# A change to a kernel

A Trainium2 kernel in raw Bass. Each change is traced through the code before it is run; then its result is given, and at the end why.

## The inputs

From the reference program:

~~~python
kernel_name = 'mk_xattn_ffn_d1_seqx_r4_268c5f'
~~~

The reference program's inputs, by name, type and shape:

~~~text
x: float32 [2, 1024, 256]
ctx_1024: float32 [2, 77, 256]
mask_BxSxS2_bk1: bool [2, 1024, 77]
L0_xattn_Wq: float32 [256, 1024]
L0_xattn_Wk: float32 [256, 1024]
L0_xattn_Wv: float32 [256, 1024]
L0_xattn_Wo: float32 [1024, 256]
L0_xattn_bo: float32 [256]
L0_ffn_w1: float32 [8, 704, 256]
L0_ffn_w2: float32 [8, 256, 704]
L0_ffn_w3: float32 [8, 704, 256]
L0_ffn_new_w1: float32 [1, 704, 256]
L0_ffn_new_w2: float32 [1, 256, 704]
L0_ffn_new_w3: float32 [1, 704, 256]
L0_ffn_gate_weight: float32 [8, 256]
L0_ffn_new_gate_weight: float32 [1, 256]
L0_ffn_gate_bias: float32 [1]
~~~

## The kernel

This version passes the check below. Parts that the changes do not touch are left out, as marked.

~~~python
# ... lines 1 to 4 stand in the diff
F32, F16, BF16 = mybir.dt.float32, mybir.dt.float16, mybir.dt.bfloat16
I32, U32, U8 = mybir.dt.int32, mybir.dt.uint32, mybir.dt.uint8
ALU = mybir.AluOpType
ACT = mybir.ActivationFunctionType
AX = mybir.AxisListType
P = 128
B, N, D = 2, 1024, 256
T = B * N
J = 77
HEADS, DH = 16, 64
INNER = HEADS * DH
HJ = HEADS * J
HJP = 1280
NCH = HJP // P
PAIRS = HEADS // 2
PJ = 2 * J
KD = D // P
E9 = 9
HID = 704
HC = 6
HB = 2 * HID // P
HCUT = HID // P * P
NT = T // P
# ... lines 28 to 31 left out
WC = W13C + HC * D
EARLY = 7
SLOTS = 3
# ... lines 35 to 38 left out
QC = WC // 4
SC_H = [6, 6, 4]
LN_EPS = 1e-5
SP_P, SP_B, SP_W = 1024.0, 64.0, 64.0
MASKED = -3.0e38
Z_ONE = 16.635532
C_ID, C_TRI, C_IOTA, C_LT, C_TOK, C_P = 0, 128, 256, 384, 465, 481
C_ALL = 483
def at_least(eng, sem, n):
    if n > 0:
        eng.wait_ge(sem, n)
def build(nc, x, ctxT, mask, wq, wk, wv, wo, bo, wt, gate, gbias, consts, out):
    with ExitStack() as ctx:
        def sb(name, shape, dt):
            return ctx.enter_context(nc.sbuf_tensor(name, shape, dt))
        def sem(name):
            return ctx.enter_context(nc.semaphore(name))
        def sems(name, n):
            return [sem(f"{name}{k}") for k in range(n)]
# ... lines 58 to 61 left out
        idb = sb("idb", [P, P], BF16)
        trib = sb("trib", [P, P], BF16)
        onesb = sb("onesb", [P, P], BF16)
        iota16 = sb("iota16", [P, P], F16)
        bo_b = sb("bo_b", [P, D], F32)
        gb_b = sb("gb_b", [P, E9], F32)
# ... lines 68 to 73 stand in the diff
        idx_all = sb("idx_all", [P, NF], U32)
        cw_all = sb("cw_all", [P, NF], F32)
        eid = sb("eid", [P, NF], I32)
        stage = sb("stage", [P, SLOTS, QC], F32)
        WORK = 37328
        work = sb("work", [P, WORK], mybir.dt.uint8)
        ps = ctx.enter_context(nc.psum_tensor("ps", [P, 8, 512], F32))
        def view(base, off, shape, dt):
            n = int(np.prod(shape)) * mybir.dt.size(dt)
            v = base[:, off:off + n].bitcast(dt)
            names = "abcd"[:len(shape)]
            if len(shape) > 1:
                v = v.rearrange(f"p ({' '.join(names)}) -> p {' '.join(names)}", **dict(zip(names[1:], shape[1:])))
            return v, off + n
# ... lines 88 to 97 left out
        a_hi, o = lview(o, [KD, B, HJ], F16)
        a_lo, o = lview(o, [KD, B, HJ], F16)
# ... lines 100 to 104 left out
        b_hi, o = lview(o, [B, NCH, D], F16)
# ... lines 106 to 109 left out
        assert o <= v1_end, (o, v1_end)
        o = 0
        ebuf1, o = view(work, o, [HJP], F32)
# ... lines 113 to 119 stand in the diff
        x1b, o = view(work, o, [2, D], F32)
        xn2b, o = view(work, o, [2, D], F32)
        xn2t, o = view(work, o, [KD, P], F32)
        ROUTE = o
        xbuf, o = view(work, o, [2, D], F32)
        xnb, o = view(work, o, [2, D], F32)
# ... lines 126 to 162 left out
        def pview(off, shape, dt):
            n = int(np.prod(shape)) * mybir.dt.size(dt)
            v = pro[:, off // 2:(off + n) // 2].bitcast(dt)
            names = "abcd"[:len(shape)]
            if len(shape) > 1:
                v = v.rearrange(f"p ({' '.join(names)}) -> p {' '.join(names)}", **dict(zip(names[1:], shape[1:])))
            return v, off + n
        o = 0
        wq_sb, o = pview(o, [INNER // P, D], F32)
        wk_sb, o = pview(o, [KD, INNER], F32)
        wv_sb, o = pview(o, [KD, INNER], F32)
# ... lines 174 to 180 stand in the diff
        held = con[:, C_TRI + 4 * NT + 12:C_TRI + 4 * NT + 12 + NF].bitcast(I32)
        assert 4 * NT + 12 + NF <= P
        x_all = w_all[:, 0:NT * D * 2].bitcast(F32).rearrange("p (i d) -> p i d", d=D)
        R = {}
# ... lines 185 to 193 left out
        ]:
            if name == "sel":
                assert o <= ROUTE_MID, (o, ROUTE_MID)
            if name == "slot":
                R["ecmp"], _ = view(work, o, [NF2, E9], F32)
            if name == "u1":
                R["ueq2"], o2 = view(work, o, [2, NT, NF2], F16)
# ... lines 201 to 208 stand in the diff
        stats1, stat1_ok, rstd1 = sem("stats1"), sem("stat1_ok"), sem("rstd1")
        vz_ok, kv_mm, k_ok = (sem(n) for n in ("vz_ok", "kv_mm", "k_ok"))
        v_half = sems("v_half", 2)
        a_mm, a_hi_ok, a_lo_ok = sem("a_mm"), sem("a_hi_ok"), sem("a_lo_ok")
        b_mm, b_hi_ok, b_lo_ok = sem("b_mm"), sem("b_hi_ok"), sem("b_lo_ok")
        w_in = sems("w_in", SLOTS)
        w_sc_ok, w_hi_ok, w_lo_ok = sem("w_sc_ok"), sem("w_hi_ok"), sem("w_lo_ok")
        x_in, xr_in = sems("x_in", 2), sems("xr_in", 2)
        x1_out, xn2_out, xn2_late = sems("x1_out", 2), sems("xn2_out", 2), sems("xn2_late", 2)
        xn_ok, xt_mm, xh_ok, xl_ok, sc_mm = (sem(n) for n in ("xn_ok", "xt_mm", "xh_ok", "xl_ok", "sc_mm"))
        max_ok, sub_ok, exp_ok, sum_ok, rec_ok, norm_ok = (sem(n) for n in (
# ... lines 220 to 223 left out
        rt = sem("rt")
        cut_ok, max8_ok = sem("cut_ok"), sem("max8_ok")
        x0_mm, x0h_ok, x0l_ok = sem("x0_mm"), sem("x0h_ok"), sem("x0l_ok")
        s16_ok, rank_mm, top_ok, sig_ok, v1_ok, u1_ok, v2_ok, map_mm, idx_ok, eid_ok, tab_ok, held_ok = (sem(n) for n in (
            "s16_ok", "rank_mm", "top_ok", "sig_ok", "v1_ok", "u1_ok", "v2_ok", "map_mm", "idx_ok", "eid_ok", "tab_ok", "held_ok"))
        zero_ok, zero_out, clear = sem("zero_ok"), sem("zero_out"), sem("clear")
        g_in, s_out = sems("g_in", 2), sems("s_out", 2)
        fxh_ok, fxl_ok, w13_mm, silu_ok, h_ok = (sem(n) for n in (
            "fxh_ok", "fxl_ok", "w13_mm", "silu_ok", "h_ok"))
        hh_ok, hl_ok, w2_mm, y_ok = (sem(n) for n in ("hh_ok", "hl_ok", "w2_mm", "y_ok"))
# ... lines 234 to 240 stand in the diff
            return 0 <= s - lag < NT
        def cap(n):
            return min(n, NT)
        F_FIRST, F_LAST = -3, NF + 5
        Y_BANKS = (7, 4)
# ... lines 246 to 251 left out
        W_LAST = W_STEP + 2 * EARLY - W_PRE // 2
        def on_w(n):
            return W_STEP <= n < W_LAST
        def w_at(n):
            return W_PRE + 2 * (n - W_STEP)
# ... lines 257 to 263 stand in the diff
            return w_all[:, off:off + QC]
        def stored(eng, i):
            if i < 0:
                return
            if i < K1:
# ... lines 269 to 284 stand in the diff
        def map_of(ph):
            if ph == 0:
                return [ps[:, ID_BANK[0], 0:NF1]] + [ps[:, CW_BANK, v * NF1:(v + 1) * NF1] for v in range(2)]
            return [ps[:, ID_BANK[1], v * NF2:(v + 1) * NF2] for v in range(3)]
        block = ctx.enter_context(nc.Block())
        @block.sync
        def _(sp):
            half = INNER // 2
            sp.dma_start(ctx_sb, ctxT.rearrange("(k p) j -> p k j", p=P)).then_inc(ctx_in, 16)
            for g in range(2):
                sp.dma_start(wk_sb[:, :, g * half:(g + 1) * half],
                             wk[:, g * half:(g + 1) * half].rearrange("(k p) n -> p k n", p=P)).then_inc(wk_in[g], 16)
            x_tiles = x.rearrange("(i p) d -> p i d", p=P)
# ... lines 298 to 303 stand in the diff
                if g == 0:
# ... lines 305 to 316 stand in the diff
            for rows in (slice(T, T + P), slice(T + P, TR)):
                sp.dma_start(acc[rows, :], zero).then_inc(zero_out, 16)
                sp.dma_start(xn2_rows[rows, :], zero).then_inc(zero_out, 16)
# ... lines 320 to 329 stand in the diff
            def load_xr(i):
                at_least(sp, x1_ok, i - 1)
                sp.dma_start(xrb[:, i % 2], xv[i]).then_inc(xr_in[i % 2], 16)
            def store_x1(i):
                sp.wait_ge(x1_ok, i + 1)
                sp.dma_start(acc[i * P:(i + 1) * P, :], x1b[:, i % 2]).then_inc(x1_out[i % 2], 16)
            def store_xn2(i):
                sp.wait_ge(xn2_ok, i + 1)
                landed = xn2_out[i % 2] if i < K1 else xn2_late[i % 2]
                sp.dma_start(xn2_rows[i * P:(i + 1) * P, :], xn2b[:, i % 2]).then_inc(landed, 16)
            def step(n):
                if on(n, -2) and n >= 0:
                    load_x(n + 2)
                if on(n, LAG_X1 + 1):
                    store_x1(n - LAG_X1 - 1)
                if on(n, LAG_G):
                    store_xn2(n - LAG_G)
                if on(n, 1):
                    load_xr(n - 1)
                if n == 1:
                    load_w(W_PRE - 1)
                if W_STEP <= n + 1 < W_LAST:
                    load_w(w_at(n + 1))
                    load_w(w_at(n + 1) + 1)
                if n == W_LAST:
                    load_w(4 * EARLY)
# ... lines 356 to 363 stand in the diff
            store_xn2(NT - 4)
            store_x1(NT - 2)
            store_xn2(NT - 3)
            load_w(4 * EARLY + 3)
            store_x1(NT - 1)
            store_xn2(NT - 2)
            def turn_hidden(t):
                at_least(sp, w2_mm, t - 1)
                sp.wait_ge(hl_ok, t + 1)
                sp.dma_start_transpose(out=ht[:, t % 2], in_=hs[:, t % 2]).then_inc(ht_in[t % 2], 16)
# ... lines 374 to 398 left out
            for k in range(2):
                sp.wait_ge(s_out[k], 16 * (NF // 2))
        @block.tensor
        def _(pe):
            def head_values(w, m, bank):
                for k in range(KD):
# ... lines 405 to 445 stand in the diff
            pe.wait_ge(cpy, 1)
            warm(WARM, WARM_BANK)
            pe.wait_ge(ctx_in, 16)
            for m in range(PAIRS):
# ... lines 450 to 456 stand in the diff
                for k in range(KD):
                    mm = pe.transpose(ps[:, 7, k * P:(k + 1) * P], xnb[:, i % 2, k * P:(k + 1) * P], con[:, C_ID:C_ID + P])
                mm.then_inc(xt_mm, 1)
            def scores(i):
                par, b = i % 2, i // TPB
                pe.wait_ge(xl_ok, i + 1)
                h0 = 0
                for c, nh in enumerate(SC_H):
# ... lines 465 to 469 left out
                    for k in range(KD):
                        for lhs, rhs in ((x_h, a_hi_f), (x_l, a_hi_f), (x_h, a_lo_f)):
                            col = b * HJ + k * B * HJ + h0 * J
                            mm = pe.matmul(dst, lhs[:, par, k, :], rhs[:, col:col + w], start=False,
                                           stop=(k == KD - 1 and rhs is a_lo_f))
                    mm.then_inc(sc_mm, 1)
                    h0 += nh
            def prob_turn(i):
                pe.wait_ge(norm_ok, i + 1)
# ... lines 479 to 484 stand in the diff
                    mm.then_inc(pt_mm, 1)
            def project(i):
                b = i // TPB
                at_least(pe, x1_ok, i)
                for c in range(NCH):
                    if c % 4 == 0:
                        pe.wait_ge(pl_ok, 3 * i + c // 4 + 1)
                    for n, (lhs, rhs) in enumerate(((pt_h, b_hi_f), (pt_l, b_hi_f), (pt_h, b_lo_f))):
                        col = b * (NCH * D) + c * D
                        mm = pe.matmul(ps[:, 6, 0:D], lhs[:, c, :], rhs[:, col:col + D],
                                       start=(c == 0 and n == 0), stop=(c == NCH - 1 and n == 2))
                mm.then_inc(out_mm, 1)
            def gate_turn(i):
# ... lines 498 to 501 left out
                for k in range(KD):
                    mm = pe.transpose(ps[:, 7, k * P:(k + 1) * P], xn2b[:, i % 2, k * P:(k + 1) * P], con[:, C_ID:C_ID + P])
# ... lines 504 to 510 left out
            def ranks(ph):
# ... lines 512 to 517 left out
                for i in range(n):
                    mm = pe.matmul(rank[:, (i + 1) * E9:].rearrange("p (i e) -> p i e", e=E9), onesb[:],
                                   s16[:, i, :].unsqueeze(1).to_broadcast([P, n - i, E9]), start=False, stop=(i == n - 1),
                                   skip_group_check=True)
                mm.then_inc(rank_mm, 1)
            def first_ids():
                for q in range(2 * K1):
                    pe.wait_ge(v1_ok, q // K1 + 1)
                    mm = pe.matmul(map_of(0)[0], vhot1[:, q, :], R["u1"][:, q // K1, q % K1, 0, :],
                                   start=(q == 0), stop=(q == 2 * K1 - 1))
                mm.then_inc(map_mm, 1)
            def first_weights():
                pe.wait_ge(u1_ok, 1)
                for q in range(2 * K1):
                    mm = pe.matmul(ps[:, CW_BANK, 0:2 * NF1], vhot1[:, q, :],
                                   R["u1"][:, q // K1, q % K1, 1:3, :].rearrange("p v t -> p (v t)"),
                                   start=(q == 0), stop=(q == 2 * K1 - 1))
                mm.then_inc(map_mm, 1)
            def second_map():
                for q in range(2 * NT):
                    pe.wait_ge(v2_ok, q // 8 + 1)
                    hot = vhot2a[:, q, :] if q < V2 else vhot2b[:, q - V2, :]
                    mm = pe.matmul(ps[:, ID_BANK[1], 0:3 * NF2], hot, u2[:, q // NT, q % NT].rearrange("p v t -> p (v t)"),
                                   start=(q == 0), stop=(q == 2 * NT - 1))
# ... lines 542 to 558 stand in the diff
                    pe.wait_ge(b_lo_ok, NCH)
                if on(n, 0) and n not in (0, 1):
                    scores(n)
                if n == LAG_G:
                    pe.wait_ge(bc_in, 48)
                if n == NT - 1:
                    gate_logits(n - LAG_G)
                elif on(n, LAG_G):
                    gate_turn(n - LAG_G)
                if on(n, LAG_OUT):
                    project(n - LAG_OUT)
                if on(n, LAG_G) and n != NT - 1:
                    gate_logits(n - LAG_G)
            def first_turn():
                pe.wait_ge(g_in[0], 16)
                pe.wait_ge(pl_ok, 3 * NT)
                for k in range(KD):
                    mm = pe.transpose(ps[:, X0_BANK, k * P:(k + 1) * P], xg[:, 0, k * P:(k + 1) * P], con[:, C_ID:C_ID + P])
                mm.then_inc(x0_mm, 1)
            def drain():
# ... lines 579 to 585 left out
                pe.wait_ge(sub_ok, 3 * NT)
                warm(WARM_IDS, WARM_LATE)
                first_ids()
                gate_logits(NT + 1 - LAG_G)
                warm(WARM_OUT, WARM_LATE)
                project(NT - 1)
                first_turn()
                gate_turn(NT - 3)
# ... lines 594 to 603 stand in the diff
            for n in range(NT):
                step(n)
# ... lines 606 to 608 left out
            def up(t, wbase, after_gates):
# ... lines 610 to 613 left out
                half = HID // 2
                for c in range(4):
# ... lines 616 to 619 left out
                    for k in range(KD):
                        for n, (block, pl) in enumerate(((k, 0), (KD + k, 0), (k, 1))):
                            off = pl * WC + k * 2 * HID + c * half
                            mm = pe.matmul(ps[:, c, 0:half], xt[:, t % 2, block, :], weights(wbase + off, half),
# ... lines 624 to 663 left out
                    down(s - 2, eids.pop(s - 2) * (2 * WC))
        @block.scalar
# ... lines 666 to 689 stand in the diff
                act.wait_ge(w_sc_ok, c + 1)
                act.activation(w_chunk(c, 0), stage[:, c % SLOTS, :], ACT.Copy).then_inc(w_hi_ok, 1)
            def w_direct(c):
                act.wait_ge(w_in[c % SLOTS], c // SLOTS * 16 + 16)
                act.activation(w_chunk(c, 0), stage[:, c % SLOTS, :], ACT.Copy, scale=SP_W).then_inc(w_hi_ok, 1)
            def x_high(i):
                act.wait_ge(xt_mm, i + 1)
                at_least(act, sc_mm, 3 * (i - 1))
                act.activation(x_h[:, i % 2], ps[:, 7, 0:D].rearrange("p (k t) -> p k t", k=KD), ACT.Copy).then_inc(xh_ok, 1)
            def exp(i):
                act.wait_ge(sub_ok, 3 * i + 3)
                act.activation(ebuf[i % 2][:, 0:HJ], ebuf[i % 2][:, 0:HJ], ACT.Exp, scale=DH ** -0.5).then_inc(exp_ok, 1)
            def p_high(i):
                at_least(act, out_mm, i)
                for g, (c0, c1) in enumerate(((0, 4), (4, 8), (8, 10))):
                    act.wait_ge(pt_mm, 3 * i + g + 1)
                    act.activation(pt_h[:, c0:c1, :], ps[:, 3 + g, 0:(c1 - c0) * P].rearrange("p (c t) -> p c t", t=P),
                                   ACT.Copy, scale=SP_P).then_inc(ph_ok, 1)
            def gate_copy(i):
                act.wait_ge(xn2t_mm, i + 1)
                at_least(act, gate_mm, i)
                act.activation(xn2t, ps[:, 7, 0:D].rearrange("p (k t) -> p k t", k=KD), ACT.Copy).then_inc(xn2t_ok, 1)
            def sigmoids():
# ... lines 713 to 736 stand in the diff
                    w_high(w_at(n))
                    w_high(w_at(n) + 1)
                if n == LAG_G:
# ... lines 740 to 762 stand in the diff
            gate_copy(NT - LAG_G)
            w_direct(4 * EARLY)
            p_high(NT - 1)
            gate_copy(NT + 1 - LAG_G)
            w_direct(4 * EARLY + 1)
# ... lines 768 to 774 left out
            def silu(t):
                at_least(act, hl_ok, t - 1)
                for c in range(2):
                    act.wait_ge(w13_mm, 4 * t + c + 1)
                    act.activation(sg[:, t % 2, c * HID // 2:(c + 1) * HID // 2], ps[:, c, 0:HID // 2], ACT.Silu,
                                   scale=1.0 / SP_W).then_inc(silu_ok, 1)
# ... lines 781 to 824 left out
        def _(dve):
            dve.memset(onesb[:], 1.0)
            dve.memset(xn2t, 0.0).then_inc(zero_ok, 1)
            dve.memset(ebuf[0][:, HJ:HJP], 0.0)
            dve.memset(ebuf[1][:, HJ:HJP], 0.0)
# ... lines 830 to 868 stand in the diff
                                  ALU.subtract).then_inc(xl_ok, 1)
            def score_banks():
                h0 = 0
                for c, nh in enumerate(SC_H):
                    yield h0, nh, ps[:, c, 0:nh * J].rearrange("p (h j) -> p h j", j=J)
                    h0 += nh
            def maxima(i):
                for c, (h0, nh, src) in enumerate(score_banks()):
                    dve.wait_ge(sc_mm, 3 * i + (c + 1))
                    dve.tensor_reduce(mx[:, i % 2, h0:h0 + nh], src, AX.X, ALU.max).then_inc(max_ok, 1)
# ... lines 879 to 990 left out
                link(dve.tensor_scalar(r["first"], r["cex"], float(NF1), float(P), ALU.min, ALU.mult))
                link(dve.tensor_tensor(slot, rank[:, 0:n, :], by_expert(r["first"], n), ALU.add))
# ... lines 993 to 1041 left out
                link(dve.scalar_tensor_tensor(out=r["first"], in0=r["cex"], scalar=float(P), in1=r["g128"], op0=ALU.mult,
                                              op1=ALU.subtract))
# ... lines 1044 to 1052 left out
                pf = r["pf"].rearrange("p k i -> p (k i)")[:, 8 * g:8 * g + 8]
                row_hot(hot, pf, 8).then_inc(v2_ok, 1)
            def step(n):
# ... lines 1056 to 1062 stand in the diff
                    x_low(n + 1)
                if on(n, LAG_X1):
                    residual(n - LAG_X1)
                if on(n, 0):
                    maxima(n)
                if on(n, LAG_X1):
                    stats(n - LAG_X1)
                if on(n, 0):
# ... lines 1071 to 1100 stand in the diff
            def first_low():
                dve.wait_ge(x0h_ok, 1)
                dve.tensor_tensor(xt[:, 0, KD:2 * KD, :], ps[:, X0_BANK, 0:D].rearrange("p (k t) -> p k t", k=KD),
                                  xt[:, 0, 0:KD, :], ALU.subtract).then_inc(x0l_ok, 1)
            def drain():
                dve.wait_ge(xt_mm, NT)
# ... lines 1107 to 1131 left out
                stats(NT - 1)
                aggregate(NT - 1)
                normalise2(NT - 2)
# ... lines 1135 to 1149 stand in the diff
            def first_shares():
                shares()
                link(tile_value(r["u1"][:, :, :, 1, :], ueq1, 1, K1, NF1))
                tile_value(r["u1"][:, :, :, 2, :], ueq1, 2, K1, NF1).then_inc(u1_ok, 1)
            def fx_low(t):
                dve.wait_ge(fxh_ok, t)
                dve.tensor_tensor(xs[:, t % 2, D:2 * D], xg[:, t % 2], xs[:, t % 2, 0:D], ALU.subtract).then_inc(fxl_ok, 1)
            def hidden(t):
                for c in range(2):
                    cols = slice(c * HID // 2, (c + 1) * HID // 2)
# ... lines 1160 to 1217 left out
                    held_of(1)
            for n in range(F_FIRST, F_LAST):
# ... lines 1220 to 1241 stand in the diff
            def norm(i):
                pool.wait_ge(rec_ok, i + 1)
                e3 = ebuf[i % 2][:, 0:HJ].rearrange("p (h j) -> p h j", j=J)
                pool.tensor_tensor(e3, e3, rr[:, i % 2].unsqueeze(2).to_broadcast([P, HEADS, J]), ALU.mult).then_inc(norm_ok, 1)
            def bias(i):
                pool.wait_ge(xr_in[i % 2], (i // 2) * 16 + 16)
                pool.tensor_tensor(xrb[:, i % 2], xrb[:, i % 2], bo_b[:], ALU.add).then_inc(xb_ok, 1)
# ... lines 1249 to 1253 left out
            def step(n):
                if n == 2:
                    pool.wait_ge(bc_in, 48)
                if on(n, 2):
                    bias(n - 2)
                if on_w(n - 1):
                    w_low(w_at(n - 1) + 1)
                if n == 0:
                    w_low(0)
                    w_low(1)
                if on(n, 1):
# ... lines 1265 to 1277 stand in the diff
            pool.wait_ge(zero_out, 64)
            pool.wait_ge(pt_mm, 3 * NT)
# ... lines 1280 to 1335 left out
def kernel(**inputs):
# ... lines 1337 to 1360 left out
    ins, args = {}, []
    for name, v in arrays.items():
        v = np.ascontiguousarray(v)
        ins["in_" + name] = v
        args.append(nc.dram_tensor("in_" + name, v.shape, mybir.dt.from_np(v.dtype), kind="ExternalInput").ap())
# ... lines 1366 to 1369 left out
~~~

## The check

Each version is built for the chip and then run in the instruction-level simulator with its race detector on. The run must end, and the outputs must be finite and agree with the reference within bounds. A version can fail by a data race, a semaphore race, a deadlock, NaN or inf, wrong values, a read of memory that it has not written, or a refusal by the build. The simulator fills memory that was never written with NaN and refuses most reads of bytes that still belong to an earlier tile.

## Change 1, to the kernel above

~~~diff
--- before.py
+++ after.py
@@ -1,4 +1,5 @@
 from contextlib import ExitStack
+import itertools
 import numpy as np
 import concourse.bass as bass
 from concourse import mybir
@@ -68,6 +69,8 @@
         gate_sb = sb("gate_sb", [P, KD, E9], F32)
         mv_all = sb("mv_all", [P, NT, 2], F32)
         rstd_all = sb("rstd_all", [P, NT], F32)
+        nmr_all = sb("nmr_all", [P, NT], F32)
+        st_all = sb("st_all", [P, 4, 6], F32)
         mhalf = sb("mhalf", [P, NT], F32)
         eps = sb("eps", [P, 1], F32)
         lg = sb("lg", [P, NT, E9], F32)
@@ -113,7 +116,6 @@
         mask32, _ = view(work, o, [NT * J // 4], U32)
         mask8 = mask32.bitcast(U8).rearrange("p (i j) -> p i j", j=J)
         pt_h, o = view(work, o, [NCH, P], F16)
-        st_all, _ = view(work, o, [NT * 6], F32)
         pt_l, o = view(work, o, [NCH, P], F16)
         b_lo, o = view(work, o, [B, NCH, D], F16)
         xrb, o = view(work, o, [2, D], F32)
@@ -174,7 +176,7 @@
         wo_sb, o = pview(o, [INNER // P, D], F32)
         ctx_sb, o = pview(o, [KD, B * J], F32)
         kt, o = pview(o, [PAIRS, B * J], F32)
-        vz, o = pview(o, [2, B, HJP], F32)
+        vz, o = pview(o, [3, B, HJP], F32)
         assert o <= 5 * 2 * WC * 2, o
         top_val = con[:, C_TRI:C_TRI + 2 * NT + 6]
         top_idx = con[:, C_TRI + 2 * NT + 6:C_TRI + 4 * NT + 12].bitcast(U32)
@@ -201,8 +203,9 @@
             R[name], o = view(work, o, shape, dt)
             o = (o + 3) // 4 * 4
         assert max(o, o2) <= ROUTE_END, (o, o2, ROUTE_END)
-        con_in, bc_in, ctx_in, wv_in, mask_in = (sem(n) for n in ("con_in", "bc_in", "ctx_in", "wv_in", "mask_in"))
-        wk_in, wq_in, wo_in, xall_in = sems("wk_in", 2), sems("wq_in", 4), sems("wo_in", 2), sems("xall_in", 3)
+        con_in, bc_in, ctx_in, mask_in = (sem(n) for n in ("con_in", "bc_in", "ctx_in", "mask_in"))
+        wk_in, wq_in, wv_in = sems("wk_in", 2), sems("wq_in", 4), sems("wv_in", 2)
+        wo_in, xall_in = sems("wo_in", 2), sems("xall_in", 3)
         setup = sem("setup")
         cpy = sem("cpy")
         mask_ok = sem("mask_ok")
@@ -234,7 +237,7 @@
         xt_in, ht_in = sems("xt_in", 2), sems("ht_in", 2)
         xv = x.rearrange("(i p) d -> i p d", p=P)
         LAG_OUT, LAG_X1, LAG_XN2, LAG_G = 2, 3, 4, 5
-        A_FIRST, A_LAST, W_STEP = -2, NT + LAG_G, 2
+        W_STEP = 2
         W_PRE = 4
         WARM, WARM_IDS, WARM_OUT = 40, 30, 16
         def on(s, lag):
@@ -257,7 +260,7 @@
         def w_place(c):
             if c < W_PRE:
                 return 4 * EARLY - W_PRE + c
-            return c - W_PRE if c < 4 * EARLY else c
+            return (c - W_PRE + 4) % (4 * EARLY - 4) if c < 4 * EARLY else c
         def w_chunk(c, plane):
             q = w_place(c)
             off = (q // 4) * 2 * WC + plane * WC + (q % 4) * QC
@@ -269,16 +272,20 @@
                 eng.wait_ge(xn2_out[i % 2], 16 * (i // 2 + 1))
             else:
                 eng.wait_ge(xn2_late[i % 2], 16 * ((i - K1) // 2 + 1))
-        def chunk_pairs(c):
-            return range(c * P // PJ, min((c * P + P - 1) // PJ, PAIRS - 1) + 1)
-        def b_bank(c):
-            return ps[:, B_BANKS[c], :].rearrange("p (b d) -> p b d", b=B)
-        K_BANKS, A_BANKS, V_BANKS, B_BANKS = (0, 1, 6, 7), (2, 3, 4, 5, 0, 1), (3, 4, 5, 6), (3, 4, 5, 6, 3, 4, 5, 6, 0, 1)
+        def head_col(h):
+            return (h % 2 * PAIRS + h // 2) * J
+        def chunk_heads(c, r):
+            base = r * PAIRS * J
+            lo, hi = max(c * P - base, 0), min((c + 1) * P - base, PAIRS * J)
+            return range(lo // J, (hi - 1) // J + 1) if lo < hi else range(0)
+        def b_bank(k):
+            return ps[:, B_BANKS[k], :].rearrange("p (b d) -> p b d", b=B)
+        K_BANKS, A_BANKS, V_BANKS = (4, 5, 6, 7), (0, 1, 2, 3), (4, 5, 6)
+        B_CHUNKS, B_BANKS = (0, 5, 1, 6, 2, 8, 3, 7, 9, 4), (3, 4, 5, 6, 3, 4, 3, 4, 5, 6)
         RANK_BANK, ID_BANK, CW_BANK, X0_BANK = (0, 5), (1, 6), 5, 4
-        A_TURN = 4
         WARM_BANK, WARM_LATE = 5, 2
-        B_CUTS = (0, 4, NCH)
         X_CUTS = (0, 2, 4, NT)
+        S_CUTS = (0, 2, 4, 8, 12, NT)
         def rank_of(ph):
             n = (K1 if ph == 0 else NT) + 1
             return ps[:, RANK_BANK[ph], 0:n * E9].rearrange("p (i e) -> p i e", e=E9)
@@ -298,6 +305,9 @@
             def load_x_all(g):
                 i0, i1 = X_CUTS[g], X_CUTS[g + 1]
                 sp.dma_start(x_all[:, i0:i1], x_tiles[:, i0:i1]).then_inc(xall_in[g], 16)
+            def load_wv(g):
+                sp.dma_start(wv_sb[:, :, g * half:(g + 1) * half],
+                             wv[:, g * half:(g + 1) * half].rearrange("(k p) n -> p k n", p=P)).then_inc(wv_in[g], 16)
             for g in range(4):
                 sp.dma_start(wq_sb[:, 2 * g:2 * g + 2],
                              wq[2 * g * P:2 * (g + 1) * P].rearrange("(m p) n -> p m n", p=P)).then_inc(wq_in[g], 16)
@@ -305,12 +315,19 @@
                     load_x_all(0)
                 if g == 1:
                     sp.dma_start(con[:], consts).then_inc(con_in, 16)
+                    load_wv(0)
+            load_wv(1)
             sp.dma_start(mask32, mask).then_inc(mask_in, 16)
             load_x_all(1)
-            sp.dma_start(wv_sb, wv.rearrange("(k p) n -> p k n", p=P)).then_inc(wv_in, 16)
             for g in range(2):
                 sp.dma_start(wo_sb[:, 4 * g:4 * g + 4],
                              wo[g * half:(g + 1) * half].rearrange("(m p) n -> p m n", p=P)).then_inc(wo_in[g], 16)
+            def load_w(c):
+                at_least(sp, w_lo_ok, c - SLOTS + 1)
+                q = w_place(c)
+                sp.dma_start(stage[:, c % SLOTS, :], wt[q // 4, :, q % 4 * QC:(q % 4 + 1) * QC]).then_inc(w_in[c % SLOTS], 16)
+            for c in range(W_PRE - 1):
+                load_w(c)
             load_x_all(2)
             sp.wait_ge(zero_ok, 1)
             zero = xn2t.rearrange("p k t -> p (k t)")
@@ -320,10 +337,6 @@
             sp.dma_start(bo_b[:], bo.partition_broadcast(P)).then_inc(bc_in, 16)
             sp.dma_start(gb_b[:], gbias.partition_broadcast(P)).then_inc(bc_in, 16)
             sp.dma_start(gate_sb[:], gate.rearrange("(k p) e -> p k e", p=P)).then_inc(bc_in, 16)
-            def load_w(c):
-                at_least(sp, w_lo_ok, c - SLOTS + 1)
-                q = w_place(c)
-                sp.dma_start(stage[:, c % SLOTS, :], wt[q // 4, :, q % 4 * QC:(q % 4 + 1) * QC]).then_inc(w_in[c % SLOTS], 16)
             def load_x(i):
                 at_least(sp, xn_ok, i - 1)
                 sp.dma_start(xbuf[:, i % 2], xv[i]).then_inc(x_in[i % 2], 16)
@@ -356,8 +369,6 @@
                     load_w(4 * EARLY + 1)
                 if n == W_LAST + 1:
                     load_w(4 * EARLY + 2)
-            for c in range(W_PRE - 1):
-                load_w(c)
             for n in range(NT + 1):
                 step(n)
             store_x1(NT - 3)
@@ -405,41 +416,43 @@
                     mm = pe.matmul(ps[:, bank, 0:B * J], w[:, k, m * P:(m + 1) * P], ctx_sb[:, k, :],
                                    start=(k == 0), stop=(k == KD - 1))
                 mm.then_inc(kv_mm, 1)
-            def key_side(m0, m1):
-                for m in range(m0, m1):
-                    pe.wait_ge(k_ok, PAIRS if m >= 2 else m + 1)
-                    pe.wait_ge(wq_in[m // 2], 16)
-                    at_least(pe, a_lo_ok, 2 * m - 4)
-                    for k in range(KD):
-                        for r in range(2):
-                            rows = slice(r * DH, (r + 1) * DH)
-                            mm = pe.matmul(ps[:, A_BANKS[2 * (m % 3) + r], k * B * J:(k + 1) * B * J],
-                                           wq_sb[rows, m, k * P:(k + 1) * P], kt[rows, m, :], start=(k == 0),
-                                           stop=(k == KD - 1), skip_group_check=True)
-                            if k == KD - 1:
-                                mm.then_inc(a_mm, 1)
-            def value_side():
-                pe.wait_ge(wv_in, 16)
-                for m in range(PAIRS):
+            def key_side(m):
+                pe.wait_ge(k_ok, PAIRS if m >= 2 else m + 1)
+                pe.wait_ge(wq_in[m // 2], 16)
+                at_least(pe, a_lo_ok, 2 * m - 2)
+                for k in range(KD):
                     for r in range(2):
-                        at_least(pe, v_half[r], m - 3)
-                    head_values(wv_sb, m, V_BANKS[m % 4])
-            def make_b(c0, c1):
-                for c in range(c0, c1):
-                    if c < 8:
-                        at_least(pe, b_lo_ok, c - 3)
-                    else:
-                        pe.wait_ge(sub_ok, 3 + c - 7)
-                    pairs = chunk_pairs(c)
-                    pe.wait_ge(wo_in[pairs[-1] // 4], 16)
-                    for r in range(2):
-                        pe.wait_ge(v_half[r], PAIRS)
-                    for b in range(B):
-                        for m in pairs:
-                            mm = pe.matmul(b_bank(c)[:, b], vz[:, m % 2, b, c * P:(c + 1) * P], wo_sb[:, m, :],
-                                           start=(b == 0 and m == pairs[0]),
-                                           stop=(b == B - 1 and m == pairs[-1]), skip_group_check=True)
-                    mm.then_inc(b_mm, 1)
+                        rows = slice(r * DH, (r + 1) * DH)
+                        mm = pe.matmul(ps[:, A_BANKS[2 * (m % 2) + r], k * B * J:(k + 1) * B * J],
+                                       wq_sb[rows, m, k * P:(k + 1) * P], kt[rows, m, :], start=(k == 0),
+                                       stop=(k == KD - 1), skip_group_check=True)
+                        if k == KD - 1:
+                            mm.then_inc(a_mm, 1)
+            def value_side(m):
+                pe.wait_ge(wv_in[m // (PAIRS // 2)], 16)
+                for r in range(2):
+                    at_least(pe, v_half[r], m - 2)
+                head_values(wv_sb, m, V_BANKS[m % 3])
+            def make_b(g):
+                at_least(pe, b_lo_ok, (0, 0, 2, 6, 6)[g])
+                chunks = B_CHUNKS[2 * g:2 * g + 2]
+                todo = []
+                for k, c in zip((2 * g, 2 * g + 1), chunks):
+                    own = [(k, c, r, b, m) for r in range(2) for b in range(B) for m in chunk_heads(c, r)]
+                    todo.append(own)
+                terms = [t for pair in itertools.zip_longest(*todo) for t in pair if t]
+                for g2 in sorted({m // 4 for _, _, _, _, m in terms}):
+                    pe.wait_ge(wo_in[g2], 16)
+                for r in range(2):
+                    pe.wait_ge(v_half[r], PAIRS)
+                first, last = [t[0] for t in todo], [t[-1] for t in todo]
+                for t in terms:
+                    k, c, r, b, m = t
+                    rows = slice(r * DH, (r + 1) * DH)
+                    mm = pe.matmul(b_bank(k)[:, b], vz[rows, m % 3, b, c * P:(c + 1) * P], wo_sb[rows, m, :],
+                                   start=(t in first), stop=(t in last), skip_group_check=True)
+                    if t in last:
+                        mm.then_inc(b_mm, 1)
             def warm(n, bank):
                 for _ in range(n):
                     pe.matmul(ps[:, bank, 0:P], onesb[:], onesb[:], start=True, stop=True)
@@ -450,7 +463,6 @@
                 pe.wait_ge(wk_in[m // (PAIRS // 2)], 16)
                 at_least(pe, k_ok, m - 3)
                 head_values(wk_sb, m, K_BANKS[m % 4])
-            key_side(0, A_TURN)
             def norm_turn(i):
                 pe.wait_ge(xn_ok, i + 1)
                 at_least(pe, lg_ok, i - 1 - LAG_G)
@@ -479,6 +491,8 @@
                 for g, c0 in enumerate((0, 4, 8)):
                     at_least(pe, ph_ok, 3 * i + g - 2)
                     at_least(pe, pl_ok, 3 * i + g - 2)
+                    if i == 0 and g == 2:
+                        pe.wait_ge(b_lo_ok, NCH - 1)
                     for c in range(c0, min(c0 + 4, NCH)):
                         mm = pe.transpose(ps[:, 3 + g, (c % 4) * P:(c % 4 + 1) * P], ebuf[i % 2][:, c * P:(c + 1) * P],
                                           con[:, C_ID:C_ID + P])
@@ -542,17 +556,16 @@
                 mm.then_inc(map_mm, 1)
             def step(n):
                 if n == LAG_OUT:
-                    pe.wait_ge(b_lo_ok, NCH - 3)
+                    pe.wait_ge(b_lo_ok, NCH - 2)
                 if n == NT - 1:
                     gate_turn(n - LAG_G)
                 if on(n, LAG_OUT):
                     prob_turn(n - LAG_OUT)
                 if n in (0, 1):
                     scores(n)
-                    if n == 0:
-                        value_side()
                     norm_turn(n + 1)
-                    make_b(*B_CUTS[n:n + 2])
+                    for g in range(3 * n, 3 + 2 * n):
+                        make_b(g)
                 elif on(n, -1):
                     norm_turn(n + 1)
                 if n == LAG_OUT:
@@ -594,10 +607,18 @@
                 gate_logits(NT - 3)
                 gate_turn(NT - 2)
                 gate_logits(NT - 2)
+            for m in range(3):
+                key_side(m)
+            value_side(0)
+            key_side(3)
             pe.wait_ge(con_in, 16)
-            for n in range(A_FIRST, 0):
-                step(n)
-            key_side(A_TURN, PAIRS)
+            norm_turn(0)
+            value_side(1)
+            for m in range(4, PAIRS):
+                key_side(m)
+                value_side(m - 2)
+            for m in (6, 7):
+                value_side(m)
             pe.wait_ge(a_lo_ok, HEADS)
             pe.wait_ge(setup, 1)
             pe.wait_ge(mask_ok, 1)
@@ -666,24 +687,29 @@
         def _(act):
             def a_high(h):
                 act.wait_ge(a_mm, h + 1)
-                act.activation(a_hi[:, :, :, h * J:(h + 1) * J],
-                               ps[:, A_BANKS[h % 6], 0:KD * B * J].rearrange("p (k b j) -> p k b j", k=KD, b=B),
+                act.activation(a_hi[:, :, :, head_col(h):head_col(h) + J],
+                               ps[:, A_BANKS[h % 4], 0:KD * B * J].rearrange("p (k b j) -> p k b j", k=KD, b=B),
                                ACT.Copy).then_inc(a_hi_ok, 1)
             def v_even(m):
-                rows, j0 = slice(0, DH), m * PJ
+                rows, j0 = slice(0, DH), head_col(2 * m)
                 act.wait_ge(kv_mm, PAIRS + m + 1)
-                act.activation(vz[rows, m % 2, :, j0:j0 + J],
-                               ps[rows, V_BANKS[m % 4], 0:B * J].rearrange("p (b j) -> p b j", b=B),
+                act.activation(vz[rows, m % 3, :, j0:j0 + J],
+                               ps[rows, V_BANKS[m % 3], 0:B * J].rearrange("p (b j) -> p b j", b=B),
                                ACT.Copy).then_inc(v_half[0], 1)
             for m in range(PAIRS):
                 act.wait_ge(kv_mm, m + 1)
                 act.activation(kt[:, m, :], ps[:, K_BANKS[m % 4], 0:B * J], ACT.Copy).then_inc(k_ok, 1)
-            for h in range(2 * A_TURN):
-                a_high(h)
-            def b_high(c0, c1):
-                for c in range(c0, c1):
-                    act.wait_ge(b_mm, c + 1)
-                    act.activation(b_hi[:, :, c, :], b_bank(c), ACT.Copy, scale=SP_B).then_inc(b_hi_ok, 1)
+            def b_high(g):
+                act.wait_ge(b_mm, 2 * g + 2)
+                for k in (2 * g, 2 * g + 1):
+                    act.activation(b_hi[:, :, B_CHUNKS[k], :], b_bank(k), ACT.Copy, scale=SP_B).then_inc(b_hi_ok, 1)
+            def normalise(i):
+                at_least(act, x_in[i % 2], (i // 2) * 16)
+                at_least(act, xt_mm, i - 1)
+                act.wait_ge(rstd1, 4 * sum(i >= c for c in S_CUTS[:-1]))
+                src = x_all[:, i] if i < 2 else xbuf[:, i % 2]
+                act.activation(xnb[:, i % 2], src, ACT.Identity, bias=nmr_all[:, i:i + 1],
+                               scale=rstd_all[:, i:i + 1]).then_inc(xn_ok, 1)
             def w_high(c):
                 act.wait_ge(w_in[c % SLOTS], c // SLOTS * 16 + 16)
                 act.activation(stage[:, c % SLOTS, :], stage[:, c % SLOTS, :], ACT.Copy, scale=SP_W).then_inc(w_sc_ok, 1)
@@ -713,24 +739,33 @@
                 act.wait_ge(top_ok, NT)
                 act.activation(R["sgm"], top_val[:, 0:2 * NT].rearrange("p (i k) -> p k i", k=2), ACT.Sigmoid).then_inc(sig_ok, 1)
             def step(n):
+                if n == 0:
+                    w_high(0)
+                    x_high(1)
+                    b_high(0)
+                    w_high(1)
+                    exp(0)
+                    normalise(2)
+                    b_high(1)
+                    b_high(2)
+                    return
+                if n == 1:
+                    w_high(2)
+                    x_high(2)
+                    normalise(3)
+                    w_high(W_PRE - 1)
+                    exp(1)
+                    b_high(3)
+                    b_high(4)
+                    return
                 if on(n, LAG_OUT):
                     p_high(n - LAG_OUT)
-                if n == 0:
-                    act.wait_ge(vz_ok, 1)
-                    for m in range(4):
-                        v_even(m)
-                    exp(n)
-                    for m in range(4, PAIRS):
-                        v_even(m)
                 if on(n, -1):
                     x_high(n + 1)
-                if n == -1:
-                    for h in range(2 * A_TURN, HEADS):
-                        a_high(h)
                 if n == W_STEP:
-                    act.wait_ge(stat1_ok, 3)
-                if n == W_STEP + 2:
                     act.wait_ge(b_mm, NCH)
+                if n == W_STEP + (4 * EARLY - 4 - W_PRE) // 2:
+                    act.wait_ge(stat1_ok, len(S_CUTS) - 1)
                 if n == NT - 1:
                     gate_copy(n - LAG_G)
                 if on_w(n):
@@ -740,23 +775,32 @@
                     act.wait_ge(zero_out, 64)
                 if on(n, LAG_G) and n != NT - 1:
                     gate_copy(n - LAG_G)
-                if n == 0:
-                    for c in range(W_PRE - 1):
-                        b_high(c, c + 1)
-                        w_high(c)
-                    b_high(W_PRE - 1, B_CUTS[1])
-                if n == 1:
-                    b_high(B_CUTS[1], B_CUTS[1] + 2)
-                if on(n, 0) and n > 0:
+                if on(n, -2):
+                    normalise(n + 2)
+                if on(n, 0):
                     exp(n)
-                if n == 1:
-                    b_high(B_CUTS[1] + 2, NCH)
-                    w_high(W_PRE - 1)
             def first_high():
                 act.wait_ge(x0_mm, 1)
                 act.activation(xt[:, 0, 0:KD, :], ps[:, X0_BANK, 0:D].rearrange("p (k t) -> p k t", k=KD),
                                ACT.Copy).then_inc(x0h_ok, 1)
-            for n in range(A_FIRST, NT):
+            def key_pair(m):
+                a_high(2 * m)
+                a_high(2 * m + 1)
+            act.wait_ge(vz_ok, 1)
+            for m in range(3):
+                key_pair(m)
+            v_even(0)
+            normalise(0)
+            key_pair(3)
+            v_even(1)
+            normalise(1)
+            x_high(0)
+            for m in range(4, PAIRS):
+                key_pair(m)
+                v_even(m - 2)
+            for m in (6, 7):
+                v_even(m)
+            for n in range(NT):
                 step(n)
             act.wait_ge(sc_mm, 3 * NT)
             p_high(NT - 2)
@@ -830,39 +874,33 @@
             dve.memset(mhalf[:], -0.5)
             dve.memset(eps[:], LN_EPS).then_inc(cpy, 1)
             def v_odd(m):
-                rows, j0 = slice(DH, P), m * PJ + J
+                rows, j0 = slice(DH, P), head_col(2 * m + 1)
                 dve.wait_ge(kv_mm, PAIRS + m + 1)
-                dve.tensor_copy(vz[rows, m % 2, :, j0:j0 + J],
-                                ps[rows, V_BANKS[m % 4], 0:B * J].rearrange("p (b j) -> p b j", b=B)).then_inc(v_half[1], 1)
-            def b_low(c0, c1):
-                for c in range(c0, c1):
-                    dve.wait_ge(b_hi_ok, c + 1)
-                    dve.scalar_tensor_tensor(out=b_lo[:, :, c, :], in0=b_bank(c), scalar=SP_B, in1=b_hi[:, :, c, :],
+                dve.tensor_copy(vz[rows, m % 3, :, j0:j0 + J],
+                                ps[rows, V_BANKS[m % 3], 0:B * J].rearrange("p (b j) -> p b j", b=B)).then_inc(v_half[1], 1)
+            def b_low(g):
+                for k in (2 * g, 2 * g + 1):
+                    c = B_CHUNKS[k]
+                    dve.wait_ge(b_hi_ok, k + 1)
+                    dve.scalar_tensor_tensor(out=b_lo[:, :, c, :], in0=b_bank(k), scalar=SP_B, in1=b_hi[:, :, c, :],
                                              op0=ALU.mult, op1=ALU.subtract).then_inc(b_lo_ok, 1)
-            def stats1_of(i):
-                dve.bn_stats(st_all[:, i * 6:(i + 1) * 6], x_all[:, i, :]).then_inc(stats1, 1)
-            def aggregate1(i0, i1):
+            def stats1_of(i0, i1):
                 for i in range(i0, i1):
+                    dve.bn_stats(st_all[:, i % 4], x_all[:, i, :]).then_inc(stats1, 1)
+            def aggregate1(g):
+                for i in range(*S_CUTS[g:g + 2]):
                     dve.wait_ge(stats1, i + 1)
-                    ins = dve.bn_aggr(mv_all[:, i, :], st_all[:, i * 6:(i + 1) * 6])
+                    ins = dve.bn_aggr(mv_all[:, i, :], st_all[:, i % 4])
                 ins.then_inc(stat1_ok, 1)
-            def a_low(h0, h1):
-                for h in range(h0, h1):
+            def a_low(m):
+                for h in (2 * m, 2 * m + 1):
                     dve.wait_ge(a_hi_ok, h + 1)
-                    src = ps[:, A_BANKS[h % 6], 0:KD * B * J].rearrange("p (k b j) -> p k b j", k=KD, b=B)
-                    dve.tensor_tensor(a_lo[:, :, :, h * J:(h + 1) * J], src, a_hi[:, :, :, h * J:(h + 1) * J],
-                                      ALU.subtract).then_inc(a_lo_ok, 1)
+                    src = ps[:, A_BANKS[h % 4], 0:KD * B * J].rearrange("p (k b j) -> p k b j", k=KD, b=B)
+                    cols = slice(head_col(h), head_col(h) + J)
+                    dve.tensor_tensor(a_lo[:, :, :, cols], src, a_hi[:, :, :, cols], ALU.subtract).then_inc(a_lo_ok, 1)
             dve.wait_ge(xall_in[0], 16)
-            for i in range(X_CUTS[1]):
-                stats1_of(i)
-            aggregate1(0, X_CUTS[1])
-            a_low(0, 2)
-            def normalise(i):
-                at_least(dve, x_in[i % 2], (i // 2) * 16)
-                at_least(dve, xt_mm, i - 1)
-                src = x_all[:, i] if i < 2 else xbuf[:, i % 2]
-                dve.tensor_scalar(xnb[:, i % 2], src, mv_all[:, i:i + 1, 0], rstd_all[:, i:i + 1], ALU.subtract,
-                                  ALU.mult).then_inc(xn_ok, 1)
+            stats1_of(0, 2)
+            aggregate1(0)
             def x_low(i):
                 dve.wait_ge(xh_ok, i + 1)
                 dve.tensor_tensor(x_l[:, i % 2], ps[:, 7, 0:D].rearrange("p (k t) -> p k t", k=KD), x_h[:, i % 2],
@@ -1056,7 +1094,12 @@
                 if on(n, 1):
                     sums(n - 1)
                 if n == 1:
-                    b_low(B_CUTS[1], B_CUTS[1] + 2)
+                    b_low(1)
+                    b_low(2)
+                    dve.wait_ge(xall_in[2], 16)
+                    stats1_of(4, 6)
+                if n == 2:
+                    b_low(4)
                 if on(n, LAG_OUT):
                     p_low(n - LAG_OUT)
                 if on(n, -1) and n not in (0, 1):
@@ -1071,30 +1114,22 @@
                     shift(n)
                 if on(n, LAG_X1):
                     aggregate(n - LAG_X1)
-                if n == 0:
-                    dve.wait_ge(vz_ok, 1)
-                    for m in range(PAIRS):
-                        v_odd(m)
                 if n in (0, 1):
                     x_low(n + 1)
-                if n == 0:
-                    dve.wait_ge(rstd1, 4)
-                if n == 2:
-                    dve.wait_ge(rstd1, 6)
-                if on(n, -2):
-                    normalise(n + 2)
                 if on(n, LAG_XN2):
                     normalise2(n - LAG_XN2)
                 if n == 0:
-                    dve.wait_ge(xall_in[2], 16)
-                    for c in range(B_CUTS[1]):
-                        b_low(c, c + 1)
-                        for i in range(X_CUTS[2] + 3 * c, X_CUTS[2] + 3 * c + 3):
-                            stats1_of(i)
-                    aggregate1(X_CUTS[2], NT)
+                    b_low(0)
                 if n == 1:
-                    b_low(B_CUTS[1] + 2, NCH)
+                    stats1_of(6, 8)
+                    aggregate1(2)
+                    b_low(3)
                     dve.wait_ge(bc_in, 48)
+                for g in (3, 4):
+                    if n in (4 * g - 9, 4 * g - 8):
+                        stats1_of(4 * g + 2 * (n - 4 * g + 9) - 4, 4 * g + 2 * (n - 4 * g + 9) - 2)
+                    if n == 4 * g - 8:
+                        aggregate1(g)
                 if on(n, LAG_G):
                     logits(n - LAG_G)
                     pick(n - LAG_G)
@@ -1135,15 +1170,21 @@
                 logits(NT - 3)
                 pick(NT - 3)
                 w_rest(4 * EARLY + 1)
-            dve.wait_ge(rstd1, 2)
-            step(A_FIRST)
-            a_low(2, 2 * A_TURN)
-            step(A_FIRST + 1)
-            a_low(2 * A_TURN, HEADS)
+            dve.wait_ge(vz_ok, 1)
+            for m in range(3):
+                a_low(m)
+            v_odd(0)
+            a_low(3)
+            v_odd(1)
+            x_low(0)
+            for m in range(4, PAIRS):
+                a_low(m)
+                v_odd(m - 2)
+            for m in (6, 7):
+                v_odd(m)
             dve.wait_ge(xall_in[1], 16)
-            for i in range(X_CUTS[1], X_CUTS[2]):
-                stats1_of(i)
-            aggregate1(X_CUTS[1], X_CUTS[2])
+            stats1_of(2, 4)
+            aggregate1(1)
             for n in range(NT):
                 step(n)
             drain()
@@ -1220,22 +1261,25 @@
                 fstep(n)
         @block.gpsimd
         def _(pool):
-            def rstd_first(i0, i1, n):
-                pool.wait_ge(stat1_ok, n + 1)
-                pool.tensor_scalar(rstd_all[:, i0:i1], mv_all[:, i0:i1, 1], LN_EPS, None, ALU.add).then_inc(rstd1, 1)
-                pool.wait_ge(rstd1, 2 * n + 1)
-                pool.tensor_tensor(rstd_all[:, i0:i1], rstd_all[:, i0:i1], mhalf[:, i0:i1], ALU.pow).then_inc(rstd1, 1)
+            def rstd_first(g):
+                i = slice(*S_CUTS[g:g + 2])
+                pool.wait_ge(stat1_ok, g + 1)
+                pool.tensor_scalar(rstd_all[:, i], mv_all[:, i, 1], LN_EPS, None, ALU.add).then_inc(rstd1, 1)
+                pool.tensor_scalar(nmr_all[:, i], mv_all[:, i, 0], -1.0, None, ALU.mult).then_inc(rstd1, 1)
+                pool.wait_ge(rstd1, 4 * g + 2)
+                pool.tensor_tensor(rstd_all[:, i], rstd_all[:, i], mhalf[:, i], ALU.pow).then_inc(rstd1, 1)
+                pool.wait_ge(rstd1, 4 * g + 3)
+                pool.tensor_tensor(nmr_all[:, i], nmr_all[:, i], rstd_all[:, i], ALU.mult).then_inc(rstd1, 1)
             pool.memset(vz, 0.0).then_inc(vz_ok, 1)
             pool.wait_ge(con_in, 16)
             pool.tensor_copy(idb[:], con[:, C_ID:C_ID + P])
             pool.tensor_copy(trib[:], con[:, C_TRI:C_TRI + P])
             pool.tensor_copy(iota16[:], con[:, C_IOTA:C_IOTA + P]).then_inc(setup, 1)
             pool.wait_ge(cpy, 1)
-            rstd_first(0, X_CUTS[1], 0)
+            rstd_first(0)
             pool.wait_ge(mask_in, 16)
-            pool.wait_ge(xn_ok, 1)
             pool.tensor_scalar(maskb, mask8, MASKED, None, ALU.mult).then_inc(mask_ok, 1)
-            rstd_first(X_CUTS[1], X_CUTS[2], 1)
+            rstd_first(1)
             def w_low(c):
                 pool.wait_ge(w_hi_ok, c + 1)
                 pool.tensor_tensor(w_chunk(c, 1), stage[:, c % SLOTS, :], w_chunk(c, 0), ALU.subtract).then_inc(w_lo_ok, 1)
@@ -1265,13 +1309,15 @@
                     norm(n - 1)
                 if n == 1:
                     w_low(2)
-                    rstd_first(X_CUTS[2], NT, 2)
+                    rstd_first(2)
                     w_low(W_PRE - 1)
+                if n in (5, 9):
+                    rstd_first(n // 4 + 2)
                 if on_w(n):
                     w_low(w_at(n))
                 if on(n, LAG_X1):
                     rstd(n - LAG_X1)
-            for n in range(A_FIRST, NT + 1):
+            for n in range(NT + 1):
                 step(n)
             bias(NT - 1)
             pool.wait_ge(idx_ok, 1)
~~~

### Trace

1. Hunks in order.
- Imports: `itertools`. New tiles `nmr_all`, `st_all [P,4,6]`; the `st_all` view in `work` goes.
- `vz` goes from 2 to 3 planes. `wv_in` becomes two semaphores.
- `w_place` rotates the chunk places. New `head_col`, `chunk_heads`, `B_CHUNKS`, `S_CUTS`; new bank tuples.
- SP: `wv` in halves, `load_w` of the first three chunks earlier.
- PE: `key_side` on 4 banks, `value_side(m)`, `make_b(g)` on 64-row halves, new prologue order, `prob_turn` and `step` waits altered.
- ACT: head layout, `b_high(g)`, and `normalise` arrives here.
- DVE: `normalise` leaves, `stats1_of` is spread over steps, `b_low(g)`.
- Pool: `rstd_first` gains `nmr_all`, four `rstd1` increments per group.

2. Weight places. Is x or the prologue data overwritten early? For c = 4..27 the place is c % 24: c=4 goes to 4, c=23 to 23, c=24..27 to 0..3. `w_at(n)` = 4+2(n-2), so c=24 falls at n=12, which is where ACT takes `act.wait_ge(stat1_ok, len(S_CUTS) - 1)`. Places 4 to 23 begin at n=2, behind `act.wait_ge(b_mm, NCH)`, so the PE has finished with `vz` and `wo_sb`. The pool's low plane follows `w_hi_ok`. The exact base of `pro` is left out; the size assert of five expert blocks fits. Nothing found.

3. `vz` space: the views come to 8192·4 + 1232 + 4928 + 30720 = 69648 bytes if `wo_sb` ends the list as printed. The build asserts the bound itself; 5·2·WC·2 is well above that for any WC that holds the weights.

4. Can two heads of one plane meet in a chunk? Planes go by m % 3. A chunk of 128 columns over heads of 77 touches at most three consecutive m, all different mod 3. Chunk 0, r=0: m 0,1. Chunk 4: r=0 columns 512..615 give m 6,7; r=1 columns 616..639 give m 0. Chunk 9: r=1, m 6,7. The rest of each plane is zero by `pool.memset(vz, 0.0)`, waited on through `vz_ok` by both writers. The layout of heads is consistent in `a_hi`, `a_lo` and `vz`; values hold.

5. `make_b` starts. First term per chunk has `start`, which clears the whole bank; the b=1 columns then overwrite on clear bits. Banks by k: 3,4 / 5,6 / 3,4 / 3,4 / 5,6, with waits 0,0,2,6,6 on `b_lo_ok`. Group 2 reuses group 0's banks (needs 2), group 3 reuses group 2's (needs 6), group 4 reuses group 1's (needs 4, has 6). Sound.

6. Row tiles in `make_b`. Each matmul now uses `vz[rows,...]` on 64 rows. Groups pair an r=0 chunk with an r=1 chunk in different banks. Chunk 4 has both: its terms are r=0 b0 m6,m7, b1 m6,m7, then r=1 b0 m0, b1 m0. Chunk 9 has 4 terms, so after the zip the tail is chunk 4's fourth r=0 term directly followed by its r=1 terms, same bank 6. The Trainium skill (PSUM) says that different row tiles must not write one bank at the same time and that software must order them. Nothing separates these. That is a hazard on the chip; whether the detector models it cannot be read here.

7. Statistics. Groups 0-1, 2-3, 4-7, 8-11, 12-15 in four slots. Group 3 runs at n=3 (8,9) and n=4 (10,11), group 4 at n=7,8. Each group is aggregated before its slots are rewritten, with `dve.wait_ge(stats1, i + 1)` before each read. The pool matches: 2 at n=1, 3 at n=5, 4 at n=9. `rstd1` thresholds: i=0 needs 4, i=2 needs 8, i=4 needs 12, i=12 needs 20. Both initial increments must be in before `4 * g + 2`. Fine.

8. ACT `normalise`: bias and scale are `[P,1]` operands, legal. `xnb` reuse waits on `xt_mm` i-1, `xbuf` on `x_in`. Closed for those buffers.

9. Moving `normalise` off DVE takes an order with it. What kept `norm_turn(i)` from overwriting bank 7 while `x_low(i-1)` still reads it? `norm_turn(i)` waits only `pe.wait_ge(xn_ok, i + 1)` and `lg_ok` for i-1-LAG_G. Before the change, DVE step n ran `x_low(n + 1)` and then `normalise(n + 2)`. DVE is a FIFO, so `xn_ok` ≥ i+1 came behind the read of `x_low(i-1)`. Now `xn_ok` comes from ACT, which orders at most `x_high(i-1)`. A different source of order is needed.

10. Each trip by hand:
- i=1: `scores(0)` waits `xl_ok` 1 first. Ordered.
- i=2: `scores(1)` waits `xl_ok` 2 first. Ordered.
- i=3, PE step 2: `pe.wait_ge(b_lo_ok, NCH - 2)` is 8, met by `b_low(3)`, which DVE step 1 issues after `x_low(2)`. Ordered.
- i=4, PE step 3, needs `xl_ok` 4 from `x_low(3)`, in DVE step 2. That step runs `sums(1)`, `b_low(4)`, `p_low(0)`, `x_low(3)`, then `maxima(2)`.

11. What PE has waited for before `norm_turn(4)`: in step 2, `b_lo_ok` 9 and NCH (`b_low(4)`, ahead of `x_low(3)`), `scores(2)` with `xl_ok` 3, `project(0)` with `pl_ok` 3 (`p_low(0)`, ahead of `x_low(3)`). In step 3, `prob_turn(1)`: `norm_ok` 2, from `sums(1)`, and `pl_ok` at most 3. `scores(3)`, which has `xl_ok` 4, comes only after `norm_turn(4)`. Lines 465-469 in `scores` are left out, but `scores(2)` cannot wait for `x_low(3)` by its own banks 0 to 2.

12. Could ACT carry it? `normalise(4)` in ACT step 2 follows `p_high(0)`, `x_high(3)`, two `w_high`, and waits `x_in[0]` 32, `xt_mm` 3, `rstd1` 12. `exp(2)`, which waits on DVE, is issued after it. `rstd1` 12 stems from `aggregate1(2)` in DVE step 1. `x_in` comes from `load_x(4)` on `xn_ok` 3. None is behind `x_low(3)`. The open pair is therefore PE transpose into bank 7 against DVE reading `ps[:, 7, 0:D]`, same bytes.

13. i=5 and 6 are ordered: `project(1)` and `project(2)` wait for `x1_ok` 1 and 2, from `residual(0)` and `residual(1)`, which DVE issues after `x_low(4)` and `x_low(5)`. From step 5 `gate_turn` also uses bank 7; its opening lines are left out and may order later trips. They do not run before `norm_turn(4)`.

14. Weighing: the lost DVE order on bank 7 is first met at `norm_turn(4)` and needs no unlucky timing for a detector that looks at ordering. The chunk 4 row tiles fall in the same class. The remaining counts balance, so no deadlock is seen. The forecast is a data race on PSUM bank 7 between `norm_turn` and `x_low`.

Verdict before the run: it fails with a data race (chance of passing: 14 in 100).

### Result

The version failed with a data race.

~~~text
PsumBankConflict: PSUM bank conflict (core 0): PE WRITE(ps) and the earlier PE WRITE(ps) both use PSUM bank 6, partitions 0-31, and nothing orders them: the earlier instruction is PE instruction #200 and engine PE is only synchronized with PE instructions through #157. PSUM collision: two Tensor Engine matmuls from different row tiles (stationary operands at SBUF partitions 0 and 64, tiling mode 64x128) write the same PSUM bank quadrant (partitions 0-127 and 0-127) without ordering. The PE array runs different row tiles of one tiling mode concurrently; on trn2 this is NRT error 1004 (PSUM_COLLISION) at 4 or more fp32 columns per matmul and silently wrong sums at 1-2 columns.
Prior Instruction I-795 :  PE Matmult out=[dt.float32@ps_set+3328:[[4096, 128], [1, 256]]] in=[dt.float32@w_all_set+12288:[[39168, 64], [1, 256]], dt.float32@w_all_set+18436:[[39168, 64], [1, 128]]] start_tensor_calc=False stop_tensor_calc=False tile_size=(64, 128) tile_position=(0, 0) 
Current Instruction I-796 :  PE Matmult out=[dt.float32@ps_set+3072:[[4096, 128], [1, 256]]] in=[dt.float32@w_all_set+2517248:[[39168, 64], [1, 256]], dt.float32@w_all_set+2521348:[[39168, 64], [1, 128]]] start_tensor_calc=False stop_tensor_calc=False tile_size=(64, 128) tile_position=(64, 0) 
~~~

## Trying a fix

Step 6 found it: I-795 is chunk 4's last r=0 term (ps+3328, bank 6, b=1), I-796 its first r=1 term (ps+3072, partition 64). Completion must separate them. Only chunk 4 mixes halves. Bank 7 from steps 9 to 12 gets its lost `xl_ok` order.

~~~diff
--- before.py
+++ after.py
@@ -209,4 +209,5 @@
         setup = sem("setup")
         cpy = sem("cpy")
+        row_turn = sem("row_turn")
         mask_ok = sem("mask_ok")
         stats1, stat1_ok, rstd1 = sem("stats1"), sem("stat1_ok"), sem("rstd1")
@@ -447,9 +448,16 @@
                     pe.wait_ge(v_half[r], PAIRS)
                 first, last = [t[0] for t in todo], [t[-1] for t in todo]
+                seams = [(u, v) for own in todo for u, v in zip(own, own[1:]) if u[2] != v[2]]
+                assert len(seams) == (1 if 4 in chunks else 0)
+                before, after = [u for u, _ in seams], [v for _, v in seams]
                 for t in terms:
                     k, c, r, b, m = t
                     rows = slice(r * DH, (r + 1) * DH)
+                    if t in after:
+                        pe.wait_ge(row_turn, 1)
                     mm = pe.matmul(b_bank(k)[:, b], vz[rows, m % 3, b, c * P:(c + 1) * P], wo_sb[rows, m, :],
                                    start=(t in first), stop=(t in last), skip_group_check=True)
+                    if t in before:
+                        mm.then_inc(row_turn, 1)
                     if t in last:
                         mm.then_inc(b_mm, 1)
@@ -465,4 +473,5 @@
                 head_values(wk_sb, m, K_BANKS[m % 4])
             def norm_turn(i):
+                at_least(pe, xl_ok, i)
                 pe.wait_ge(xn_ok, i + 1)
                 at_least(pe, lg_ok, i - 1 - LAG_G)
~~~

The last r=0 matmul of chunk 4 increments `row_turn`, and the first r=1 matmul waits for it; the increment precedes the wait, so it cannot deadlock. `norm_turn(i)` now waits for `x_low(i - 1)`, a wait that `scores(i - 1)` makes anyway and that needs nothing from `norm_turn(i)`. One more semaphore is used. The main risk is another lost order of the moved `normalise`, in left-out lines that the first failure hid. Chance of passing: 72 in 100.

The patched version passed the check.

The pass confirms that the order in chunk 4 was missing; the patched version was not run on a chip. It cures the fault: only one added wait splits the row tiles, and the overlap that it removes, of chunk 4's last r=0 matmul with its first r=1 matmul, is the fault itself. The `xl_ok` line holds `norm_turn(i)` back until `x_low(i - 1)` is done; no run tested it alone, so its need is not proven.

## Why change 1 failed

The Trainium skill's PSUM page gives the deciding rule: different row tiles must not write one bank at the same time, and software must order them. Before the change each matmul in `make_b` took all 128 rows, so there were no row tiles to order; `key_side` gives each r its own bank. A chip would be harmed: the page measures the collision error at 4 or more fp32 columns, and each of these matmuls writes D columns.

The trace in hindsight. The forecast of a data race was right, but it names bank 7, `norm_turn` against `x_low`; the message names the pair of step 6. Step 14's "first met at `norm_turn(4)`" holds for the bank 7 order alone: `make_b(4)` runs in PE step 1 and `norm_turn(4)` in step 3, so the row tiles come first. Step 4's "all different mod 3" fails for chunk 4: m 6 and 0 share plane 0, and a full-row matmul over the chunk would mix them; the row halves keep them apart. Step 6's doubt is settled: the detector does model row tiles. The bank 7 fault of steps 9 to 12 was not run alone, though it is likely real from the printed lines; the patched version orders it with `at_least(pe, xl_ok, i)`. Steps 2, 3, 11 and 13 touched left-out lines.

To carry over. When matmuls are split into row tiles, here 64-row halves, list for each PSUM bank which row tiles write it and look for a completion wait where the tile changes, above all in a chunk that straddles two tiles.
